# Index load merged into one transfer; interaction-sum stages, ScalarE evacuation order and top-MLP waits rearranged in the DLRM tower kernel

A Trainium2 kernel in raw Bass, reviewed for correctness before it was run.

## The reference

~~~python
import numpy as np
import jax
import jax.numpy as jnp
def _softmax(x, axis=-1):
    return jax.nn.softmax(x, axis=axis)
def _gelu(x):
    return jax.nn.gelu(x, approximate=True)
def _silu(x):
    return jax.nn.silu(x)
def _sigmoid(x):
    return jax.nn.sigmoid(x)
def _layernorm(x, axis=-1, eps=1e-05):
    m = jnp.mean(x, axis=axis, keepdims=True)
    v = jnp.var(x, axis=axis, keepdims=True)
    return (x - m) / jnp.sqrt(v + eps)
def _scatter_add(tgt, idx, src, axis=0):
    return tgt.at[idx].add(src)
def _segment_sum(src, seg, n):
    return jax.ops.segment_sum(src, seg, n)
kernel_name = 'mk_dlrm_tower_d1_rec_r8_920403'
def setup_inputs(seed: int=0):
    np.random.seed(seed)
    _w = jnp.asarray
    def _rec_inputs():
        import jax
        import jax.numpy as jnp
        _tk = jax.random.key(seed)
        dense_ctx = jax.random.normal(jax.random.fold_in(_tk, 190), (1024, 16), jnp.float32)
        ids = jnp.stack([jax.random.randint(jax.random.fold_in(_tk, 200 + f), (1024,), 0, v, jnp.int32) for f, v in enumerate([1000, 1250, 1000, 1250, 1000, 1250, 12500, 1000, 12500, 12500, 12500, 125000, 1250, 1000, 12500, 125000, 1250, 1250, 125000, 12500, 125000, 125000, 12500, 12500, 1250, 1000, 125000, 12500, 12500, 12500, 1000, 1250, 1000, 1000, 12500, 1250, 12500, 1250, 12500])], axis=1)
        tbl_0 = 0.05 * jax.random.normal(jax.random.fold_in(_tk, 500 + 0), (1000, 32), jnp.float32)
        tbl_1 = 0.05 * jax.random.normal(jax.random.fold_in(_tk, 500 + 1), (1250, 32), jnp.float32)
        tbl_2 = 0.05 * jax.random.normal(jax.random.fold_in(_tk, 500 + 2), (1000, 32), jnp.float32)
        tbl_3 = 0.05 * jax.random.normal(jax.random.fold_in(_tk, 500 + 3), (1250, 32), jnp.float32)
        tbl_4 = 0.05 * jax.random.normal(jax.random.fold_in(_tk, 500 + 4), (1000, 32), jnp.float32)
        tbl_5 = 0.05 * jax.random.normal(jax.random.fold_in(_tk, 500 + 5), (1250, 32), jnp.float32)
        tbl_6 = 0.05 * jax.random.normal(jax.random.fold_in(_tk, 500 + 6), (12500, 32), jnp.float32)
        tbl_7 = 0.05 * jax.random.normal(jax.random.fold_in(_tk, 500 + 7), (1000, 32), jnp.float32)
        tbl_8 = 0.05 * jax.random.normal(jax.random.fold_in(_tk, 500 + 8), (12500, 32), jnp.float32)
        tbl_9 = 0.05 * jax.random.normal(jax.random.fold_in(_tk, 500 + 9), (12500, 32), jnp.float32)
        tbl_10 = 0.05 * jax.random.normal(jax.random.fold_in(_tk, 500 + 10), (12500, 32), jnp.float32)
        tbl_11 = 0.05 * jax.random.normal(jax.random.fold_in(_tk, 500 + 11), (125000, 32), jnp.float32)
        tbl_12 = 0.05 * jax.random.normal(jax.random.fold_in(_tk, 500 + 12), (1250, 32), jnp.float32)
        tbl_13 = 0.05 * jax.random.normal(jax.random.fold_in(_tk, 500 + 13), (1000, 32), jnp.float32)
        tbl_14 = 0.05 * jax.random.normal(jax.random.fold_in(_tk, 500 + 14), (12500, 32), jnp.float32)
        tbl_15 = 0.05 * jax.random.normal(jax.random.fold_in(_tk, 500 + 15), (125000, 32), jnp.float32)
        tbl_16 = 0.05 * jax.random.normal(jax.random.fold_in(_tk, 500 + 16), (1250, 32), jnp.float32)
        tbl_17 = 0.05 * jax.random.normal(jax.random.fold_in(_tk, 500 + 17), (1250, 32), jnp.float32)
        tbl_18 = 0.05 * jax.random.normal(jax.random.fold_in(_tk, 500 + 18), (125000, 32), jnp.float32)
        tbl_19 = 0.05 * jax.random.normal(jax.random.fold_in(_tk, 500 + 19), (12500, 32), jnp.float32)
        tbl_20 = 0.05 * jax.random.normal(jax.random.fold_in(_tk, 500 + 20), (125000, 32), jnp.float32)
        tbl_21 = 0.05 * jax.random.normal(jax.random.fold_in(_tk, 500 + 21), (125000, 32), jnp.float32)
        tbl_22 = 0.05 * jax.random.normal(jax.random.fold_in(_tk, 500 + 22), (12500, 32), jnp.float32)
        tbl_23 = 0.05 * jax.random.normal(jax.random.fold_in(_tk, 500 + 23), (12500, 32), jnp.float32)
        tbl_24 = 0.05 * jax.random.normal(jax.random.fold_in(_tk, 500 + 24), (1250, 32), jnp.float32)
        tbl_25 = 0.05 * jax.random.normal(jax.random.fold_in(_tk, 500 + 25), (1000, 32), jnp.float32)
        tbl_26 = 0.05 * jax.random.normal(jax.random.fold_in(_tk, 500 + 26), (125000, 32), jnp.float32)
        tbl_27 = 0.05 * jax.random.normal(jax.random.fold_in(_tk, 500 + 27), (12500, 32), jnp.float32)
        tbl_28 = 0.05 * jax.random.normal(jax.random.fold_in(_tk, 500 + 28), (12500, 32), jnp.float32)
        tbl_29 = 0.05 * jax.random.normal(jax.random.fold_in(_tk, 500 + 29), (12500, 32), jnp.float32)
        tbl_30 = 0.05 * jax.random.normal(jax.random.fold_in(_tk, 500 + 30), (1000, 32), jnp.float32)
        tbl_31 = 0.05 * jax.random.normal(jax.random.fold_in(_tk, 500 + 31), (1250, 32), jnp.float32)
        tbl_32 = 0.05 * jax.random.normal(jax.random.fold_in(_tk, 500 + 32), (1000, 32), jnp.float32)
        tbl_33 = 0.05 * jax.random.normal(jax.random.fold_in(_tk, 500 + 33), (1000, 32), jnp.float32)
        tbl_34 = 0.05 * jax.random.normal(jax.random.fold_in(_tk, 500 + 34), (12500, 32), jnp.float32)
        tbl_35 = 0.05 * jax.random.normal(jax.random.fold_in(_tk, 500 + 35), (1250, 32), jnp.float32)
        tbl_36 = 0.05 * jax.random.normal(jax.random.fold_in(_tk, 500 + 36), (12500, 32), jnp.float32)
        tbl_37 = 0.05 * jax.random.normal(jax.random.fold_in(_tk, 500 + 37), (1250, 32), jnp.float32)
        tbl_38 = 0.05 * jax.random.normal(jax.random.fold_in(_tk, 500 + 38), (12500, 32), jnp.float32)
        _rk = jax.random.fold_in(_tk, 7)
        W_top1 = 0.0693375 * jax.random.normal(jax.random.fold_in(_tk, 801), (208, 512), jnp.float32)
        W_top2 = 0.0441942 * jax.random.normal(jax.random.fold_in(_tk, 802), (512, 256), jnp.float32)
        W_top3 = 0.0625 * jax.random.normal(jax.random.fold_in(_tk, 803), (256, 1), jnp.float32)
        b_top1 = jnp.zeros((512,), jnp.float32)
        b_top2 = jnp.zeros((256,), jnp.float32)
        return (dense_ctx, ids, tbl_0, tbl_1, tbl_2, tbl_3, tbl_4, tbl_5, tbl_6, tbl_7, tbl_8, tbl_9, tbl_10, tbl_11, tbl_12, tbl_13, tbl_14, tbl_15, tbl_16, tbl_17, tbl_18, tbl_19, tbl_20, tbl_21, tbl_22, tbl_23, tbl_24, tbl_25, tbl_26, tbl_27, tbl_28, tbl_29, tbl_30, tbl_31, tbl_32, tbl_33, tbl_34, tbl_35, tbl_36, tbl_37, tbl_38, W_top1, b_top1, W_top2, b_top2, W_top3)
    dense_ctx, ids, tbl_0, tbl_1, tbl_2, tbl_3, tbl_4, tbl_5, tbl_6, tbl_7, tbl_8, tbl_9, tbl_10, tbl_11, tbl_12, tbl_13, tbl_14, tbl_15, tbl_16, tbl_17, tbl_18, tbl_19, tbl_20, tbl_21, tbl_22, tbl_23, tbl_24, tbl_25, tbl_26, tbl_27, tbl_28, tbl_29, tbl_30, tbl_31, tbl_32, tbl_33, tbl_34, tbl_35, tbl_36, tbl_37, tbl_38, W_top1, b_top1, W_top2, b_top2, W_top3 = _rec_inputs()
    def _L0_rec_setup():
        import jax, jax.numpy as jnp
        import numpy as np
        LAYER_SIZES = (128, 128)
        def _cin_layer(h0, h, W):
            F0, Fi = (h0.shape[1], h.shape[1])
            K = W.shape[1]
            Wr = W.reshape(F0, Fi, K)
            return jnp.einsum('bid,bjd,ijk->bkd', h0, h, Wr)
        key = jax.random.key(seed)
        k1, k2, k3 = jax.random.split(key, 3)
        B, F0, D = (256, 39, 32)
        F1 = LAYER_SIZES[0] // 2
        x = jax.random.normal(k1, (B, F0, D), dtype=jnp.float32)
        W1 = jax.random.normal(k2, (F0 * F0, LAYER_SIZES[0]), dtype=jnp.float32) * 0.05
        W2 = jax.random.normal(k3, (F0 * F1, LAYER_SIZES[1]), dtype=jnp.float32) * 0.05
        return {'x': x, 'W1': W1, 'W2': W2}
    _L0_rec_all = _L0_rec_setup()
    _L0_rec_in = {k: v for k, v in _L0_rec_all.items() if k in ('W1', 'W2')}
    del _L0_rec_all
    return {'dense_ctx': dense_ctx, 'ids': ids, 'tbl_0': tbl_0, 'tbl_1': tbl_1, 'tbl_2': tbl_2, 'tbl_3': tbl_3, 'tbl_4': tbl_4, 'tbl_5': tbl_5, 'tbl_6': tbl_6, 'tbl_7': tbl_7, 'tbl_8': tbl_8, 'tbl_9': tbl_9, 'tbl_10': tbl_10, 'tbl_11': tbl_11, 'tbl_12': tbl_12, 'tbl_13': tbl_13, 'tbl_14': tbl_14, 'tbl_15': tbl_15, 'tbl_16': tbl_16, 'tbl_17': tbl_17, 'tbl_18': tbl_18, 'tbl_19': tbl_19, 'tbl_20': tbl_20, 'tbl_21': tbl_21, 'tbl_22': tbl_22, 'tbl_23': tbl_23, 'tbl_24': tbl_24, 'tbl_25': tbl_25, 'tbl_26': tbl_26, 'tbl_27': tbl_27, 'tbl_28': tbl_28, 'tbl_29': tbl_29, 'tbl_30': tbl_30, 'tbl_31': tbl_31, 'tbl_32': tbl_32, 'tbl_33': tbl_33, 'tbl_34': tbl_34, 'tbl_35': tbl_35, 'tbl_36': tbl_36, 'tbl_37': tbl_37, 'tbl_38': tbl_38, 'W_top1': W_top1, 'b_top1': b_top1, 'W_top2': W_top2, 'b_top2': b_top2, 'W_top3': W_top3, 'L0_rec_W1': _L0_rec_in['W1'], 'L0_rec_W2': _L0_rec_in['W2']}
def reference(dense_ctx, ids, tbl_0, tbl_1, tbl_2, tbl_3, tbl_4, tbl_5, tbl_6, tbl_7, tbl_8, tbl_9, tbl_10, tbl_11, tbl_12, tbl_13, tbl_14, tbl_15, tbl_16, tbl_17, tbl_18, tbl_19, tbl_20, tbl_21, tbl_22, tbl_23, tbl_24, tbl_25, tbl_26, tbl_27, tbl_28, tbl_29, tbl_30, tbl_31, tbl_32, tbl_33, tbl_34, tbl_35, tbl_36, tbl_37, tbl_38, W_top1, b_top1, W_top2, b_top2, W_top3, L0_rec_W1, L0_rec_W2):
    import jax
    import jax.numpy as jnp
    def _L0_rec_ref(x, W1, W2):
        import jax, jax.numpy as jnp
        import numpy as np
        LAYER_SIZES = (128, 128)
        def _cin_layer(h0, h, W):
            F0, Fi = (h0.shape[1], h.shape[1])
            K = W.shape[1]
            Wr = W.reshape(F0, Fi, K)
            return jnp.einsum('bid,bjd,ijk->bkd', h0, h, Wr)
        conv1 = _cin_layer(x, x, W1)
        half = LAYER_SIZES[0] // 2
        hidden1 = conv1[:, :half, :]
        final1 = conv1[:, half:, :]
        conv2 = _cin_layer(x, hidden1, W2)
        final = jnp.concatenate([final1, conv2], axis=1)
        return jnp.sum(final, axis=2)
    e = jnp.stack([tbl_0[ids[:, 0]], tbl_1[ids[:, 1]], tbl_2[ids[:, 2]], tbl_3[ids[:, 3]], tbl_4[ids[:, 4]], tbl_5[ids[:, 5]], tbl_6[ids[:, 6]], tbl_7[ids[:, 7]], tbl_8[ids[:, 8]], tbl_9[ids[:, 9]], tbl_10[ids[:, 10]], tbl_11[ids[:, 11]], tbl_12[ids[:, 12]], tbl_13[ids[:, 13]], tbl_14[ids[:, 14]], tbl_15[ids[:, 15]], tbl_16[ids[:, 16]], tbl_17[ids[:, 17]], tbl_18[ids[:, 18]], tbl_19[ids[:, 19]], tbl_20[ids[:, 20]], tbl_21[ids[:, 21]], tbl_22[ids[:, 22]], tbl_23[ids[:, 23]], tbl_24[ids[:, 24]], tbl_25[ids[:, 25]], tbl_26[ids[:, 26]], tbl_27[ids[:, 27]], tbl_28[ids[:, 28]], tbl_29[ids[:, 29]], tbl_30[ids[:, 30]], tbl_31[ids[:, 31]], tbl_32[ids[:, 32]], tbl_33[ids[:, 33]], tbl_34[ids[:, 34]], tbl_35[ids[:, 35]], tbl_36[ids[:, 36]], tbl_37[ids[:, 37]], tbl_38[ids[:, 38]]], axis=1)
    z = _L0_rec_ref(e, L0_rec_W1, L0_rec_W2)
    z = z.reshape(z.shape[0], -1)
    h = jnp.concatenate([z, dense_ctx], axis=1)
    h = jnp.maximum(h @ W_top1 + b_top1, 0.0)
    h = jnp.maximum(h @ W_top2 + b_top2, 0.0)
    y = h @ W_top3
    return y
_drawn_inputs = setup_inputs
def setup_inputs(seed=0):
    import zlib
    import numpy as np
    out = dict(_drawn_inputs(seed))
    spreads = {'b_top1': (0.0, 0.1), 'b_top2': (0.0, 0.1)}
    factors = {'tbl_0': 4.72,
     'tbl_1': 4.817,
     'tbl_2': 5.017,
     'tbl_3': 5.077,
     'tbl_4': 4.972,
     'tbl_5': 4.535,
     'tbl_6': 4.74,
     'tbl_7': 4.555,
     'tbl_8': 4.862,
     'tbl_9': 4.891,
     'tbl_10': 5.114,
     'tbl_11': 4.502,
     'tbl_12': 4.843,
     'tbl_13': 4.784,
     'tbl_14': 4.585,
     'tbl_15': 4.842,
     'tbl_16': 4.228,
     'tbl_17': 4.638,
     'tbl_18': 4.751,
     'tbl_19': 4.992,
     'tbl_20': 4.816,
     'tbl_21': 4.96,
     'tbl_22': 5.052,
     'tbl_23': 5.058,
     'tbl_24': 4.701,
     'tbl_25': 4.993,
     'tbl_26': 4.906,
     'tbl_27': 4.706,
     'tbl_28': 4.801,
     'tbl_29': 4.986,
     'tbl_30': 4.305,
     'tbl_31': 4.84,
     'tbl_32': 5.011,
     'tbl_33': 4.374,
     'tbl_34': 4.546,
     'tbl_35': 4.991,
     'tbl_36': 5.071,
     'tbl_37': 4.662,
     'tbl_38': 4.751,
     'L0_rec_W2': 5.649}
    for name, (base, spread) in spreads.items():
        noise = np.random.default_rng([zlib.crc32(name.encode()), seed]).standard_normal(out[name].shape)
        drawn = base * np.exp(spread * noise) if base else spread * noise
        out[name] = jnp.asarray(drawn.astype(out[name].dtype))
    for name, factor in factors.items():
        out[name] = (out[name] * factor).astype(out[name].dtype)
    return out
~~~

## The kernel before

This version passed the check below.

~~~python
from contextlib import ExitStack
import numpy as np
import concourse.bass as bass
from concourse import mybir
from concourse.alu_op_type import AluOpType as ALU
F32 = mybir.dt.float32
BF16 = mybir.dt.bfloat16
ACT = mybir.ActivationFunctionType
B, F, D = 1024, 39, 32
K1, K2 = 128, 128
H = K1 // 2
DENSE = 16
TOP1, TOP2 = 512, 256
P = 128
Q = P // D
RPAIR = 8
NPAIR = B // (Q * RPAIR)
A = P // (Q * RPAIR)
GATHERS = -(-F // A)
FPAD = GATHERS * A
ROW_SLOTS = 6
XH_SLOTS = 8
RBLK = RPAIR // 2
NB = RBLK * P
GROUPS = 3
GF = GROUPS * F
SHIFTS = [4, 3]
RIGHTS = len(SHIFTS)
LEFTS = max(SHIFTS)
CHUNKS = sum(SHIFTS)
SHIFT_ROWS = 120
QF = Q * F
GRAM = H + F
GRUN = [3, 3, 2]
QUARTERS = 4
QPAIRS = NPAIR // QUARTERS
NQ = B // QUARTERS
I2 = -(-F // 2)
LOW = D
LOW_STEPS = LOW // 4
HIGH_STEPS = -(-(F - LOW) // 2)
KEPT_STEPS = LOW_STEPS + HIGH_STEPS
GATHER_BOUND = 5
LEAD = 2
M1, M2 = TOP1 // P, TOP2 // P
def pair_fields(p, s):
    g, i = np.divmod(np.arange(GF), F)
    return (i + s) % F, (i + CHUNKS * g + sum(SHIFTS[:p + 1]) - 1) % F
def kept_places():
    low = [(LOW * (i % 4), i // 4, i) for i in range(LOW)]
    high = [(H * ((i - LOW) % 2), LOW_STEPS + (i - LOW) // 2, i) for i in range(LOW, F)]
    return low + high
def one_hot():
    out = np.zeros((3 * F, 1 + RIGHTS, P), np.float32)
    arrays = [np.arange(P) % F] + [pair_fields(p, 0)[1] for p in range(RIGHTS)]
    for n, field in enumerate(arrays):
        for part in range(3):
            out[part * F + field, n, np.arange(len(field))] = 1.0
    return out
def dlrm_tower(nc, ids, starts, table, one_hot_sel, identity, w1_pairs, w1_mirrored, w1_kept, w1_kept_mirrored,
               w2, w_top1, b_top1,
               w_top2, b_top2, w_top3, dense_t, out):
    with ExitStack() as ctx:
        def sb(name, shape, dt=F32):
            return ctx.enter_context(nc.sbuf_tensor(name, shape, dt))
        def pb(name, shape):
            return ctx.enter_context(nc.psum_tensor(name, shape, F32))
        def sem(name):
            return ctx.enter_context(nc.semaphore(name))
        ids_raw = sb("ids_raw", [P, NPAIR, GATHERS], mybir.dt.int32)
        field_start = sb("field_start", [P, GATHERS], mybir.dt.int32)
        idx = sb("idx", [P, NPAIR, GATHERS], mybir.dt.int32)
        rows = sb("rows", [P, ROW_SLOTS, GATHERS, D])
        xh = sb("xh", [P, XH_SLOTS, RPAIR, H + FPAD])
        rest = sb("rest", [P, RPAIR, F])
        parts = sb("parts", [P, 2, RPAIR, 3, F], BF16)
        xt = sb("xt", [3 * F, 2, 2, NB], BF16)
        left = sb("left", [P, 2, LEFTS, 2, NB])
        prod = sb("prod", [GF, CHUNKS, 2, NB])
        h1t = sb("h1t", [P, 2, NB])
        xdiag = sb("xdiag", [P, 2, RPAIR, Q, F])
        gh = sb("gh", [P, I2, QPAIRS, Q, RPAIR])
        gx = sb("gx", [P, KEPT_STEPS, QPAIRS, Q, RPAIR])
        sel = sb("sel", [3 * F, 1 + RIGHTS, P], BF16)
        ident = sb("ident", [P, P])
        ident_b = sb("ident_b", [P, P], BF16)
        w1s = sb("w1s", [GF, CHUNKS, H])
        w2s = sb("w2s", [P, I2, K2])
        w1k = sb("w1k", [P, KEPT_STEPS, K1 - H])
        w1k_a = sb("w1k_a", [P, KEPT_STEPS, K1 - H])
        w1k_b = sb("w1k_b", [P, KEPT_STEPS, K1 - H])
        wt1a = sb("wt1a", [K2, TOP1])
        wt1b = sb("wt1b", [H + DENSE, TOP1])
        wt2 = sb("wt2", [P, M1, TOP2])
        wt3 = sb("wt3", [P, M2])
        bt1 = sb("bt1", [P, M1])
        bt2 = sb("bt2", [P, M2])
        z2 = sb("z2", [K2, NQ])
        z1 = sb("z1", [H + DENSE, QUARTERS, NQ])
        t1 = sb("t1", [P, M1, NQ])
        t2 = sb("t2", [P, M2, NQ])
        y = sb("y", [1, NQ])
        stage = gh[:].rearrange("p i j q r -> p (i j q r)")
        sel_raw = stage[0:3 * F, 0:(1 + RIGHTS) * P].rearrange("p (n m) -> p n m", m=P)
        w1a = stage[0:GF, NB:NB + CHUNKS * H].rearrange("p (c k) -> p c k", k=H)
        w1b = stage[0:GF, 2 * NB:2 * NB + CHUNKS * H].rearrange("p (c k) -> p c k", k=H)
        ps_left = pb("ps_left", [P, 2, NB])
        ps_right = pb("ps_right", [P, 2, NB])
        ps_main = pb("ps_main", [P, NB])
        ps_turn = pb("ps_turn", [P, NB])
        ps_gram = pb("ps_gram", [P, 2, NB])
        ps_turn_b = ps_turn[:].bitcast(BF16)
        ids_in = sem("ids_in")
        consts_in = sem("consts_in")
        weights_in = sem("weights_in")
        idx_ready = sem("idx_ready")
        gathered = [sem(f"gathered{n}") for n in range(ROW_SLOTS)]
        out_done = sem("out_done")
        diag_zeroed = sem("diag_zeroed")
        sel_ready = sem("sel_ready")
        ident_ready = sem("ident_ready")
        w1_added = sem("w1_added")
        w1_ready = sem("w1_ready")
        gx_zeroed = sem("gx_zeroed")
        w1k_ready = sem("w1k_ready")
        x_turned = sem("x_turned")
        part1_ready = sem("part1_ready")
        rest_ready = sem("rest_ready")
        part2_ready = sem("part2_ready")
        part3_ready = sem("part3_ready")
        xt_in_psum = sem("xt_in_psum")
        xt_ready = sem("xt_ready")
        diag_ready = sem("diag_ready")
        left_in_psum = sem("left_in_psum")
        left_ready = sem("left_ready")
        shifted = [[sem(f"shifted{n}_{blk}") for blk in range(2)] for n in range(2)]
        right_in_psum = sem("right_in_psum")
        prod_ready = sem("prod_ready")
        prod_used = sem("prod_used")
        h1t_ready = sem("h1t_ready")
        h1_turned = sem("h1_turned")
        h1_ready = sem("h1_ready")
        bank_full = sem("bank_full")
        bank_read = sem("bank_read")
        block = ctx.enter_context(nc.Block())
        order = []
        for j in range(NPAIR + 1):
            here = [("gram", j, k) for k in range(len(GRUN))] if j < NPAIR else []
            if j and j % QPAIRS == 0:
                quarter = j // QPAIRS - 1
                stages = [[("sum2", quarter), ("sum1", quarter)], [("top1", quarter, m) for m in range(M1)],
                          [("top2", quarter, m) for m in range(M2)], [("top3", quarter)]]
                here = sum((stages[n] + here[n:n + 1] for n in range(len(stages))), [])
            order += here
        use = {what: n for n, what in enumerate(order)}
        weights = [(w2s[:], w2), (w1k_a[:], w1_kept), (w1k_b[:], w1_kept_mirrored),
                   (wt1a[:], w_top1[H:H + K2]), (wt1b[0:H], w_top1[0:H]), (wt1b[H:H + DENSE], w_top1[H + K2:]),
                   (wt2[:], w_top2), (wt3[:], w_top3), (bt1[:], b_top1), (bt2[:], b_top2),
                   (z1[H:H + DENSE].rearrange("d a b -> d (a b)"), dense_t)]
        @block.sync
        def _(sp):
            sp.dma_start(ids_raw[:], ids).then_inc(ids_in, 16)
            sp.dma_start(field_start[:], starts).then_inc(ids_in, 16)
            for dst, src in ((ident[:], identity), (sel_raw, one_hot_sel), (w1a, w1_pairs), (w1b, w1_mirrored)):
                sp.dma_start(dst, src).then_inc(consts_in, 16)
            for j in range(NPAIR):
                if j >= 1:
                    for dst, src in weights[2 * j - 2:2 * j]:
                        sp.dma_start(dst, src).then_inc(weights_in, 16)
                sp.wait_ge(left_ready, j + 1)
                if j >= 2:
                    sp.wait_ge(prod_ready, 2 * RIGHTS * (j - 1))
                for blk in range(2):
                    for s in range(1, LEFTS):
                        sp.dma_start(left[0:SHIFT_ROWS, j % 2, s, blk], left[s:s + SHIFT_ROWS, j % 2, 0, blk])\
                          .then_inc(shifted[j % 2][blk], 16)
        @block.gpsimd
        def _(pool):
            pool.wait_ge(idx_ready, 1)
            for j in range(NPAIR):
                slot = j % ROW_SLOTS
                if j >= ROW_SLOTS:
                    pool.wait_ge(x_turned, j - ROW_SLOTS + 1)
                for g in range(GATHERS):
                    nc.gpsimd.indirect_dma_start(
                        rows[:, slot, g, :], None, table,
                        bass.IndirectOffsetOnAxis(ap=idx[:, j, g:g + 1], axis=0)).then_inc(gathered[slot], 16)
        @block.vector
        def _(dve):
            dve.wait_ge(ids_in, 32)
            nc.vector.tensor_tensor(idx[:], ids_raw[:], field_start[:].unsqueeze(1).broadcast_to([P, NPAIR, GATHERS]),
                                    ALU.add).then_inc(idx_ready, 1)
            nc.vector.memset(xdiag[:], 0.0).then_inc(diag_zeroed, 1)
            nc.vector.memset(gx[D:H, LOW_STEPS:], 0.0).then_inc(gx_zeroed, 1)
            dve.wait_ge(consts_in, 64)
            nc.vector.tensor_tensor(w1s[:], w1a, w1b, ALU.add).then_inc(w1_added, 1)
            dve.wait_ge(w1_added, 1)
            nc.vector.tensor_copy(w1s[0:F, SHIFTS[0] - 1, :], w1a[0:F, SHIFTS[0] - 1, :]).then_inc(w1_ready, 1)
            def turn_pair(j):
                slot = j % ROW_SLOTS
                dve.wait_ge(gathered[slot], 16 * GATHERS * (j // ROW_SLOTS + 1))
                if j >= XH_SLOTS:
                    dve.wait_ge(bank_full, use["gram", j - XH_SLOTS, 2] + 1)
                nc.vector.transpose(xh[:, j % XH_SLOTS, :, H:].rearrange("p r (g a) -> p g r a", a=A),
                                    rows[:, slot].rearrange("p g (r a) -> p g r a", a=A)).then_inc(x_turned, 1)
            def split_pair(j):
                x = xh[:, j % XH_SLOTS, :, H:GRAM]
                if j >= 2:
                    dve.wait_ge(xt_in_psum, j - 1)
                dve.wait_ge(x_turned, j + 1)
                nc.vector.tensor_copy(parts[:, j % 2, :, 0, :], x).then_inc(part1_ready, 1)
                dve.wait_ge(part1_ready, j + 1)
                nc.vector.tensor_tensor(rest[:], x, parts[:, j % 2, :, 0, :], ALU.subtract).then_inc(rest_ready, 1)
                dve.wait_ge(rest_ready, j + 1)
                nc.vector.tensor_copy(parts[:, j % 2, :, 1, :], rest[:]).then_inc(part2_ready, 1)
                dve.wait_ge(part2_ready, j + 1)
                nc.vector.tensor_tensor(parts[:, j % 2, :, 2, :], rest[:], parts[:, j % 2, :, 1, :],
                                        ALU.subtract).then_inc(part3_ready, 1)
            def products(j, p, blk):
                n = (RIGHTS * j + p) * 2 + blk
                c = sum(SHIFTS[:p])
                ns = SHIFTS[p]
                if p == 0:
                    dve.wait_ge(left_ready, j + 1)
                    dve.wait_ge(shifted[j % 2][blk], 16 * (LEFTS - 1) * (j // 2 + 1))
                dve.wait_ge(right_in_psum, n + 1)
                if j >= 1:
                    dve.wait_ge(prod_used, RIGHTS * (j - 1) + p + 1)
                nc.vector.tensor_tensor(prod[:, c:c + ns, blk, :],
                                        ps_right[0:GF, n % 2, :].unsqueeze(1).broadcast_to([GF, ns, NB]),
                                        left[0:GF, j % 2, 0:ns, blk, :], ALU.mult).then_inc(prod_ready, 1)
            for j in range(-LEAD, NPAIR):
                if j + LEAD < GATHER_BOUND:
                    turn_pair(j + LEAD)
                    split_pair(j + LEAD)
                if j == QPAIRS - 1:
                    dve.wait_ge(weights_in, 16 * len(weights))
                    nc.vector.tensor_tensor(w1k[:], w1k_a[:], w1k_b[:], ALU.add).then_inc(w1k_ready, 1)
                for p in range(RIGHTS):
                    if p == 1 and GATHER_BOUND <= j + LEAD + 1 < NPAIR:
                        turn_pair(j + LEAD + 1)
                        split_pair(j + LEAD + 1)
                    if 0 <= j + 1 < NPAIR:
                        for blk in range(2):
                            products(j + 1, p, blk)
        @block.scalar
        def _(act):
            act.wait_ge(consts_in, 64)
            nc.scalar.copy(ident_b[:], ident[:]).then_inc(ident_ready, 1)
            nc.scalar.copy(sel[:], sel_raw).then_inc(sel_ready, 1)
            def move_xt(j):
                act.wait_ge(xt_in_psum, j + 1)
                nc.scalar.copy(xt[:, j % 2].rearrange("p a b -> p (a b)"),
                               ps_turn_b[0:3 * F, 0:2 * NB]).then_inc(xt_ready, 1)
            def make_diag(j):
                if j >= 2:
                    act.wait_ge(bank_full, use["gram", j - 2, 2] + 1)
                if j == 0:
                    act.wait_ge(diag_zeroed, 1)
                act.wait_ge(x_turned, j + 1)
                for q in range(Q):
                    at = slice(q * D, (q + 1) * D)
                    done = nc.scalar.copy(xdiag[at, j % 2, :, q, :],
                                          xh[at, j % XH_SLOTS, :, H:GRAM])
                done.then_inc(diag_ready, 1)
            def move_left(j):
                act.wait_ge(left_in_psum, j + 1)
                if j >= 2:
                    act.wait_ge(prod_ready, 2 * RIGHTS * (j - 1))
                    for blk in range(2):
                        act.wait_ge(shifted[j % 2][blk], 16 * (LEFTS - 1) * (j // 2))
                nc.scalar.copy(left[:, j % 2, 0], ps_left[:]).then_inc(left_ready, 1)
            def move_h1t(j):
                act.wait_ge(prod_used, RIGHTS * (j + 1))
                if j >= 2:
                    act.wait_ge(h1_turned, j - 1)
                nc.scalar.copy(h1t[:, j % 2, :], ps_main[:]).then_inc(h1t_ready, 1)
            def move_h1(j):
                act.wait_ge(h1_turned, j + 1)
                if j >= XH_SLOTS:
                    act.wait_ge(bank_full, use["gram", j - XH_SLOTS, 2] + 1)
                dst = xh[:, j % XH_SLOTS, :, 0:H].rearrange("p (b r) k -> p r b k", b=2)
                nc.scalar.copy(dst, ps_turn[:].rearrange("p (r b k) -> p r b k", r=RBLK, b=2)).then_inc(h1_ready, 1)
            def move_gram(j, k):
                c = use["gram", j, k]
                quarter = j // QPAIRS
                if quarter == 0:
                    act.wait_ge(w1_ready, 1)
                    act.wait_ge(gx_zeroed, 1)
                else:
                    act.wait_ge(bank_full, use["sum1", quarter - 1] + 1)
                act.wait_ge(bank_full, c + 1)
                r = slice(sum(GRUN[:k]), sum(GRUN[:k + 1]))
                src = ps_gram[:, c % 2, 0:GRUN[k] * QF].rearrange("j (r q i) -> j i q r", r=GRUN[k], q=Q)
                for odd in range(2):
                    n = len(range(odd, F, 2))
                    nc.scalar.copy(gh[odd * H:(odd + 1) * H, 0:n, j % QPAIRS, :, r], src[0:H, odd::2])
                for a in range(4):
                    nc.scalar.copy(gx[a * LOW:(a + 1) * LOW, 0:LOW_STEPS, j % QPAIRS, :, r], src[H:H + LOW, a:LOW:4])
                for odd in range(2):
                    n = len(range(LOW + odd, F, 2))
                    last = nc.scalar.copy(gx[odd * H:odd * H + F, LOW_STEPS:LOW_STEPS + n, j % QPAIRS, :, r],
                                          src[H:GRAM, LOW + odd::2])
                last.then_inc(bank_read, 1)
            def move_sums(quarter):
                c = use["sum2", quarter]
                act.wait_ge(bank_full, c + 1)
                nc.scalar.copy(z2[:], ps_gram[:, c % 2, 0:NQ]).then_inc(bank_read, 1)
                act.wait_ge(bank_full, c + 2)
                for half in range(2):
                    last = nc.scalar.copy(z1[0:K1 - H, quarter, half * P:(half + 1) * P],
                                          ps_gram[half * H:(half + 1) * H, (c + 1) % 2, 0:P])
                last.then_inc(bank_read, 1)
            def move_top(stage, quarter, count, dst, bias):
                if quarter == 0:
                    act.wait_ge(weights_in, 16 * len(weights))
                for m in range(count):
                    c = use[stage, quarter, m]
                    act.wait_ge(bank_full, c + 1)
                    nc.scalar.activation(dst[:, m, :], ps_gram[:, c % 2, 0:NQ], ACT.Relu,
                                         bias=bias[:, m:m + 1]).then_inc(bank_read, 1)
            def give_y(quarter):
                c = use["top3", quarter]
                act.wait_ge(bank_full, c + 1)
                if quarter >= 1:
                    act.wait_ge(out_done, 16 * quarter)
                nc.scalar.copy(y[:], ps_gram[0:1, c % 2, 0:NQ]).then_inc(bank_read, 1)
                act.wait_ge(bank_read, c + 1)
                act.dma_start(out[quarter * NQ:(quarter + 1) * NQ, :].rearrange("b o -> o b"), y[:])\
                   .then_inc(out_done, 16)
            for j in range(-LEAD, NPAIR + 2):
                gram_now = 0 <= j - 1 < NPAIR
                tail_now = (j - 1) % QPAIRS == 0 and j - 1 > 0
                quarter = (j - 1) // QPAIRS - 1
                if gram_now:
                    move_h1(j - 1)
                if 0 <= j < NPAIR:
                    make_diag(j)
                if j + LEAD < NPAIR:
                    move_xt(j + LEAD)
                if tail_now:
                    move_sums(quarter)
                if gram_now:
                    move_gram(j - 1, 0)
                if tail_now:
                    move_top("top1", quarter, M1, t1, bt1)
                if gram_now:
                    move_gram(j - 1, 1)
                if j + LEAD < NPAIR:
                    move_left(j + LEAD)
                if tail_now:
                    move_top("top2", quarter, M2, t2, bt2)
                if 0 <= j < NPAIR:
                    move_h1t(j)
                if gram_now:
                    move_gram(j - 1, 2)
                if tail_now:
                    give_y(quarter)
            act.wait_ge(out_done, 16 * QUARTERS)
        @block.tensor
        def _(pe):
            def turn_x(j):
                pe.wait_ge(part3_ready, j + 1)
                if j >= 1:
                    pe.wait_ge(xt_ready, j)
                if j >= LEAD + 1:
                    pe.wait_ge(h1_ready, j - LEAD)
                for r in range(RPAIR):
                    last = nc.tensor.transpose(ps_turn_b[0:3 * F, r * P:(r + 1) * P],
                                               parts[:, j % 2, r].rearrange("p a f -> p (a f)"), ident_b[:])
                last.then_inc(xt_in_psum, 1)
            def spread_left(j):
                pe.wait_ge(xt_ready, j + 1)
                if j >= 1:
                    pe.wait_ge(left_ready, j)
                for blk in range(2):
                    last = nc.tensor.matmul(ps_left[:, blk, :], sel[:, 0, :], xt[:, j % 2, blk, :],
                                            start=True, stop=True)
                last.then_inc(left_in_psum, 1)
            def spread_right(j, p, blk):
                n = (RIGHTS * j + p) * 2 + blk
                if n >= 2:
                    pe.wait_ge(prod_ready, n - 1)
                nc.tensor.matmul(ps_right[:, n % 2, :], sel[:, 1 + p, :], xt[:, j % 2, blk, :],
                                 start=True, stop=True).then_inc(right_in_psum, 1)
            def contract(j, p):
                if j == 0:
                    pe.wait_ge(w1_ready, 1)
                if p == 0 and j >= 1:
                    pe.wait_ge(h1t_ready, j)
                pe.wait_ge(prod_ready, (RIGHTS * j + p) * 2 + 2)
                for c in range(sum(SHIFTS[:p]), sum(SHIFTS[:p + 1])):
                    for blk in range(2):
                        last = nc.tensor.matmul(ps_main[blk * H:(blk + 1) * H, :], w1s[:, c, :], prod[:, c, blk, :],
                                                start=(c == 0), stop=(c == CHUNKS - 1))
                last.then_inc(prod_used, 1)
            def turn_h1(j):
                pe.wait_ge(h1t_ready, j + 1)
                pe.wait_ge(xt_ready, min(j + LEAD + 1, NPAIR))
                if j >= 1:
                    pe.wait_ge(h1_ready, j)
                for r in range(RBLK):
                    last = nc.tensor.transpose(ps_turn[:, r * P:(r + 1) * P], h1t[:, j % 2, r * P:(r + 1) * P],
                                               ident[:])
                last.then_inc(h1_turned, 1)
            def grams(j, k):
                c = use["gram", j, k]
                if k == 0:
                    pe.wait_ge(h1_ready, j + 1)
                    pe.wait_ge(diag_ready, j + 1)
                if c >= 2:
                    pe.wait_ge(bank_read, c - 1)
                for n in range(GRUN[k]):
                    r = sum(GRUN[:k]) + n
                    last = nc.tensor.matmul(ps_gram[0:GRAM, c % 2, n * QF:(n + 1) * QF],
                                            xh[:, j % XH_SLOTS, r, 0:GRAM],
                                            xdiag[:, j % 2, r].rearrange("p q i -> p (q i)"),
                                            start=True, stop=True)
                last.then_inc(bank_full, 1)
            def sums(quarter):
                c = use["sum2", quarter]
                if quarter == 0:
                    pe.wait_ge(weights_in, 16 * len(weights))
                pe.wait_ge(bank_read, c)
                for n in range(I2):
                    of = slice(0, P if 2 * n + 1 < F else H)
                    last = nc.tensor.matmul(ps_gram[:, c % 2, 0:NQ], w2s[of, n, :],
                                            gh[of, n].rearrange("k j q r -> k (j q r)"),
                                            start=(n == 0), stop=(n == I2 - 1))
                last.then_inc(bank_full, 1)
                if quarter == 0:
                    pe.wait_ge(w1k_ready, 1)
                for n in range(KEPT_STEPS):
                    of = slice(0, P if n < LOW_STEPS else F if n == KEPT_STEPS - 1 else H + F)
                    for half in range(2):
                        last = nc.tensor.matmul(ps_gram[half * H:(half + 1) * H, (c + 1) % 2, 0:P], w1k[of, n, :],
                                                gx[of, n, half * QPAIRS // 2:(half + 1) * QPAIRS // 2]
                                                .rearrange("k j q r -> k (j q r)"),
                                                start=(n == 0), stop=(n == KEPT_STEPS - 1))
                last.then_inc(bank_full, 1)
            def top(stage, quarter, m, operands):
                c = use[stage, quarter, m] if m is not None else use[stage, quarter]
                pe.wait_ge(bank_read, c - 1)
                rows_out = P if m is not None else 1
                for n, (w, x) in enumerate(operands):
                    last = nc.tensor.matmul(ps_gram[0:rows_out, c % 2, 0:NQ], w, x,
                                            start=(n == 0), stop=(n == len(operands) - 1))
                last.then_inc(bank_full, 1)
            def top1(quarter):
                pe.wait_ge(bank_read, use["sum1", quarter] + 1)
                for m in range(M1):
                    at = slice(m * P, (m + 1) * P)
                    top("top1", quarter, m, [(wt1a[:, at], z2[:]), (wt1b[:, at], z1[:, quarter, :])])
            def top2(quarter):
                pe.wait_ge(bank_read, use["top1", quarter, M1 - 1] + 1)
                for m in range(M2):
                    top("top2", quarter, m, [(wt2[:, k, m * P:(m + 1) * P], t1[:, k, :]) for k in range(M1)])
            def top3(quarter):
                pe.wait_ge(bank_read, use["top2", quarter, M2 - 1] + 1)
                top("top3", quarter, None, [(wt3[:, k:k + 1], t2[:, k, :]) for k in range(M2)])
            pe.wait_ge(ident_ready, 1)
            pe.wait_ge(sel_ready, 1)
            for j in range(-LEAD, NPAIR + 2):
                feed = 0 <= j + 1 < NPAIR
                main = 0 <= j < NPAIR
                gram_now = 0 <= j - 1 < NPAIR
                tail_now = (j - 1) % QPAIRS == 0 and j - 1 > 0
                quarter = (j - 1) // QPAIRS - 1
                if gram_now:
                    turn_h1(j - 1)
                if main:
                    contract(j, 0)
                if feed:
                    spread_right(j + 1, 0, 0)
                if j + LEAD < NPAIR:
                    turn_x(j + LEAD)
                if feed:
                    spread_right(j + 1, 0, 1)
                if tail_now:
                    sums(quarter)
                if gram_now:
                    grams(j - 1, 0)
                if tail_now:
                    top1(quarter)
                if gram_now:
                    grams(j - 1, 1)
                if j + LEAD < NPAIR:
                    spread_left(j + LEAD)
                if tail_now:
                    top2(quarter)
                if main:
                    contract(j, 1)
                if feed:
                    spread_right(j + 1, 1, 0)
                    spread_right(j + 1, 1, 1)
                if gram_now:
                    grams(j - 1, 2)
                if tail_now:
                    top3(quarter)
def kernel(**inputs):
    from concourse import bacc
    from concourse.bass_utils import run_bass_kernel_spmd
    nc = bacc.Bacc("TRN2", target_bir_lowering=False, num_devices=1)
    arrays = {}
    def give(name, a):
        a = np.ascontiguousarray(a)
        arrays[name] = a
        return nc.dram_tensor(name, a.shape, mybir.dt.from_np(a.dtype), kind="ExternalInput").ap()
    tables = [np.asarray(inputs[f"tbl_{f}"]) for f in range(F)]
    fields = np.minimum(np.arange(FPAD), F - 1)
    ids = np.asarray(inputs["ids"])[:, fields].reshape(NPAIR, Q, RPAIR, GATHERS, A)
    ids = ids.transpose(1, 2, 4, 0, 3).reshape(P, NPAIR, GATHERS)
    start = np.concatenate([[0], np.cumsum([len(t) for t in tables])]).astype(np.int32)[fields]
    start = np.tile(start.reshape(GATHERS, A).T, (Q * RPAIR, 1))
    w1 = np.asarray(inputs["L0_rec_W1"]).reshape(F, F, K1)
    forward = np.zeros((GF, CHUNKS, H), w1.dtype)
    mirrored = np.zeros((GF, CHUNKS, H), w1.dtype)
    for p in range(RIGHTS):
        for s in range(SHIFTS[p]):
            i, j = pair_fields(p, s)
            c = sum(SHIFTS[:p]) + s
            forward[:, c], mirrored[:, c] = w1[i, j, 0:H], w1[j, i, 0:H]
    forward[(GROUPS - 1) * F:, sum(SHIFTS[:RIGHTS - 1])] = 0
    mirrored[(GROUPS - 1) * F:, sum(SHIFTS[:RIGHTS - 1])] = 0
    w2 = np.asarray(inputs["L0_rec_W2"]).reshape(F, H, K2)
    w2_rows = np.zeros((P, I2, K2), w2.dtype)
    for odd in range(2):
        n = len(range(odd, F, 2))
        w2_rows[odd * H:(odd + 1) * H, :n] = w2[odd::2].transpose(1, 0, 2)
    kept = np.zeros((2, P, KEPT_STEPS, K1 - H), w1.dtype)
    for at, n, i in kept_places():
        kept[0, at:at + i + 1, n] = w1[i, :i + 1, H:]
        kept[1, at:at + i, n] = w1[:i, i, H:]
    out = nc.dram_tensor("out", (B, 1), F32, kind="ExternalOutput").ap()
    dlrm_tower(
        nc, give("ids", ids), give("starts", start), give("table", np.concatenate(tables)), give("one_hot", one_hot()), give("identity", np.eye(P, dtype=np.float32)),
        give("w1_pairs", forward), give("w1_mirrored", mirrored),
        give("w1_kept", kept[0]), give("w1_kept_mirrored", kept[1]), give("w2", w2_rows),
        give("w_top1", np.asarray(inputs["W_top1"])),
        give("b_top1", np.asarray(inputs["b_top1"]).reshape(M1, P).T),
        give("w_top2", np.asarray(inputs["W_top2"]).reshape(M1, P, TOP2).transpose(1, 0, 2)),
        give("b_top2", np.asarray(inputs["b_top2"]).reshape(M2, P).T),
        give("w_top3", np.asarray(inputs["W_top3"]).reshape(M2, P).T),
        give("dense_t", np.asarray(inputs["dense_ctx"]).T), out)
    return run_bass_kernel_spmd(nc, [arrays], core_ids=[0]).results[0]["out"]
~~~

## The change

The change shortens start-up by packing the per-field table offsets behind the ids, so that one DMA and one semaphore step feed the index add. At each quarter boundary the kept-field sums now come before the second-layer sums. ScalarE does its `h1` move before it empties the third Gram bank of the previous pair and gives out `y`, so TensorE gets its next operand sooner. The top MLP waits for each operand's own producer instead of for a whole stage, so matmuls whose operands are already there can start early.

~~~diff
--- before.py
+++ after.py
@@ -56,9 +56,9 @@
     for n, field in enumerate(arrays):
         for part in range(3):
             out[part * F + field, n, np.arange(len(field))] = 1.0
     return out
-def dlrm_tower(nc, ids, starts, table, one_hot_sel, identity, w1_pairs, w1_mirrored, w1_kept, w1_kept_mirrored,
+def dlrm_tower(nc, ids, table, one_hot_sel, identity, w1_pairs, w1_mirrored, w1_kept, w1_kept_mirrored,
                w2, w_top1, b_top1,
                w_top2, b_top2, w_top3, dense_t, out):
     with ExitStack() as ctx:
         def sb(name, shape, dt=F32):
@@ -66,10 +66,9 @@
         def pb(name, shape):
             return ctx.enter_context(nc.psum_tensor(name, shape, F32))
         def sem(name):
             return ctx.enter_context(nc.semaphore(name))
-        ids_raw = sb("ids_raw", [P, NPAIR, GATHERS], mybir.dt.int32)
-        field_start = sb("field_start", [P, GATHERS], mybir.dt.int32)
+        ids_raw = sb("ids_raw", [P, NPAIR + 1, GATHERS], mybir.dt.int32)
         idx = sb("idx", [P, NPAIR, GATHERS], mybir.dt.int32)
         rows = sb("rows", [P, ROW_SLOTS, GATHERS, D])
         xh = sb("xh", [P, XH_SLOTS, RPAIR, H + FPAD])
         rest = sb("rest", [P, RPAIR, F])
@@ -147,9 +146,9 @@
         for j in range(NPAIR + 1):
             here = [("gram", j, k) for k in range(len(GRUN))] if j < NPAIR else []
             if j and j % QPAIRS == 0:
                 quarter = j // QPAIRS - 1
-                stages = [[("sum2", quarter), ("sum1", quarter)], [("top1", quarter, m) for m in range(M1)],
+                stages = [[("kept", quarter), ("sum2", quarter)], [("top1", quarter, m) for m in range(M1)],
                           [("top2", quarter, m) for m in range(M2)], [("top3", quarter)]]
                 here = sum((stages[n] + here[n:n + 1] for n in range(len(stages))), [])
             order += here
         use = {what: n for n, what in enumerate(order)}
@@ -159,9 +158,8 @@
                    (z1[H:H + DENSE].rearrange("d a b -> d (a b)"), dense_t)]
         @block.sync
         def _(sp):
             sp.dma_start(ids_raw[:], ids).then_inc(ids_in, 16)
-            sp.dma_start(field_start[:], starts).then_inc(ids_in, 16)
             for dst, src in ((ident[:], identity), (sel_raw, one_hot_sel), (w1a, w1_pairs), (w1b, w1_mirrored)):
                 sp.dma_start(dst, src).then_inc(consts_in, 16)
             for j in range(NPAIR):
                 if j >= 1:
@@ -186,10 +184,10 @@
                         rows[:, slot, g, :], None, table,
                         bass.IndirectOffsetOnAxis(ap=idx[:, j, g:g + 1], axis=0)).then_inc(gathered[slot], 16)
         @block.vector
         def _(dve):
-            dve.wait_ge(ids_in, 32)
-            nc.vector.tensor_tensor(idx[:], ids_raw[:], field_start[:].unsqueeze(1).broadcast_to([P, NPAIR, GATHERS]),
+            dve.wait_ge(ids_in, 16)
+            nc.vector.tensor_tensor(idx[:], ids_raw[:, 0:NPAIR], ids_raw[:, NPAIR:].broadcast_to([P, NPAIR, GATHERS]),
                                     ALU.add).then_inc(idx_ready, 1)
             nc.vector.memset(xdiag[:], 0.0).then_inc(diag_zeroed, 1)
             nc.vector.memset(gx[D:H, LOW_STEPS:], 0.0).then_inc(gx_zeroed, 1)
             dve.wait_ge(consts_in, 64)
@@ -287,9 +285,9 @@
                 if quarter == 0:
                     act.wait_ge(w1_ready, 1)
                     act.wait_ge(gx_zeroed, 1)
                 else:
-                    act.wait_ge(bank_full, use["sum1", quarter - 1] + 1)
+                    act.wait_ge(bank_full, use["sum2", quarter - 1] + 1)
                 act.wait_ge(bank_full, c + 1)
                 r = slice(sum(GRUN[:k]), sum(GRUN[:k + 1]))
                 src = ps_gram[:, c % 2, 0:GRUN[k] * QF].rearrange("j (r q i) -> j i q r", r=GRUN[k], q=Q)
                 for odd in range(2):
@@ -302,16 +300,16 @@
                     last = nc.scalar.copy(gx[odd * H:odd * H + F, LOW_STEPS:LOW_STEPS + n, j % QPAIRS, :, r],
                                           src[H:GRAM, LOW + odd::2])
                 last.then_inc(bank_read, 1)
             def move_sums(quarter):
-                c = use["sum2", quarter]
+                c = use["kept", quarter]
                 act.wait_ge(bank_full, c + 1)
-                nc.scalar.copy(z2[:], ps_gram[:, c % 2, 0:NQ]).then_inc(bank_read, 1)
-                act.wait_ge(bank_full, c + 2)
                 for half in range(2):
                     last = nc.scalar.copy(z1[0:K1 - H, quarter, half * P:(half + 1) * P],
-                                          ps_gram[half * H:(half + 1) * H, (c + 1) % 2, 0:P])
+                                          ps_gram[half * H:(half + 1) * H, c % 2, 0:P])
                 last.then_inc(bank_read, 1)
+                act.wait_ge(bank_full, c + 2)
+                nc.scalar.copy(z2[:], ps_gram[:, (c + 1) % 2, 0:NQ]).then_inc(bank_read, 1)
             def move_top(stage, quarter, count, dst, bias):
                 if quarter == 0:
                     act.wait_ge(weights_in, 16 * len(weights))
                 for m in range(count):
@@ -333,8 +331,12 @@
                 tail_now = (j - 1) % QPAIRS == 0 and j - 1 > 0
                 quarter = (j - 1) // QPAIRS - 1
                 if gram_now:
                     move_h1(j - 1)
+                if 0 <= j - 2 < NPAIR:
+                    move_gram(j - 2, 2)
+                if (j - 2) % QPAIRS == 0 and j - 2 > 0:
+                    give_y((j - 2) // QPAIRS - 1)
                 if 0 <= j < NPAIR:
                     make_diag(j)
                 if j + LEAD < NPAIR:
                     move_xt(j + LEAD)
@@ -351,12 +353,9 @@
                 if tail_now:
                     move_top("top2", quarter, M2, t2, bt2)
                 if 0 <= j < NPAIR:
                     move_h1t(j)
-                if gram_now:
-                    move_gram(j - 1, 2)
-                if tail_now:
-                    give_y(quarter)
+            give_y(QUARTERS - 1)
             act.wait_ge(out_done, 16 * QUARTERS)
         @block.tensor
         def _(pe):
             def turn_x(j):
@@ -417,48 +416,47 @@
                                             xdiag[:, j % 2, r].rearrange("p q i -> p (q i)"),
                                             start=True, stop=True)
                 last.then_inc(bank_full, 1)
             def sums(quarter):
-                c = use["sum2", quarter]
+                c = use["kept", quarter]
                 if quarter == 0:
                     pe.wait_ge(weights_in, 16 * len(weights))
+                    pe.wait_ge(w1k_ready, 1)
                 pe.wait_ge(bank_read, c)
-                for n in range(I2):
-                    of = slice(0, P if 2 * n + 1 < F else H)
-                    last = nc.tensor.matmul(ps_gram[:, c % 2, 0:NQ], w2s[of, n, :],
-                                            gh[of, n].rearrange("k j q r -> k (j q r)"),
-                                            start=(n == 0), stop=(n == I2 - 1))
-                last.then_inc(bank_full, 1)
-                if quarter == 0:
-                    pe.wait_ge(w1k_ready, 1)
                 for n in range(KEPT_STEPS):
                     of = slice(0, P if n < LOW_STEPS else F if n == KEPT_STEPS - 1 else H + F)
                     for half in range(2):
-                        last = nc.tensor.matmul(ps_gram[half * H:(half + 1) * H, (c + 1) % 2, 0:P], w1k[of, n, :],
+                        last = nc.tensor.matmul(ps_gram[half * H:(half + 1) * H, c % 2, 0:P], w1k[of, n, :],
                                                 gx[of, n, half * QPAIRS // 2:(half + 1) * QPAIRS // 2]
                                                 .rearrange("k j q r -> k (j q r)"),
                                                 start=(n == 0), stop=(n == KEPT_STEPS - 1))
                 last.then_inc(bank_full, 1)
-            def top(stage, quarter, m, operands):
-                c = use[stage, quarter, m] if m is not None else use[stage, quarter]
+                for n in range(I2):
+                    of = slice(0, P if 2 * n + 1 < F else H)
+                    last = nc.tensor.matmul(ps_gram[:, (c + 1) % 2, 0:NQ], w2s[of, n, :],
+                                            gh[of, n].rearrange("k j q r -> k (j q r)"),
+                                            start=(n == 0), stop=(n == I2 - 1))
+                last.then_inc(bank_full, 1)
+            def top(what, rows_out, operands):
+                c = use[what]
                 pe.wait_ge(bank_read, c - 1)
-                rows_out = P if m is not None else 1
-                for n, (w, x) in enumerate(operands):
+                for n, (w, x, made_by) in enumerate(operands):
+                    if use[made_by] >= c - 1:
+                        pe.wait_ge(bank_read, use[made_by] + 1)
                     last = nc.tensor.matmul(ps_gram[0:rows_out, c % 2, 0:NQ], w, x,
                                             start=(n == 0), stop=(n == len(operands) - 1))
                 last.then_inc(bank_full, 1)
             def top1(quarter):
-                pe.wait_ge(bank_read, use["sum1", quarter] + 1)
                 for m in range(M1):
                     at = slice(m * P, (m + 1) * P)
-                    top("top1", quarter, m, [(wt1a[:, at], z2[:]), (wt1b[:, at], z1[:, quarter, :])])
+                    top(("top1", quarter, m), P, [(wt1b[:, at], z1[:, quarter, :], ("kept", quarter)),
+                                                  (wt1a[:, at], z2[:], ("sum2", quarter))])
             def top2(quarter):
-                pe.wait_ge(bank_read, use["top1", quarter, M1 - 1] + 1)
                 for m in range(M2):
-                    top("top2", quarter, m, [(wt2[:, k, m * P:(m + 1) * P], t1[:, k, :]) for k in range(M1)])
+                    top(("top2", quarter, m), P, [(wt2[:, k, m * P:(m + 1) * P], t1[:, k, :], ("top1", quarter, k))
+                                                  for k in range(M1)])
             def top3(quarter):
-                pe.wait_ge(bank_read, use["top2", quarter, M2 - 1] + 1)
-                top("top3", quarter, None, [(wt3[:, k:k + 1], t2[:, k, :]) for k in range(M2)])
+                top(("top3", quarter), 1, [(wt3[:, k:k + 1], t2[:, k, :], ("top2", quarter, k)) for k in range(M2)])
             pe.wait_ge(ident_ready, 1)
             pe.wait_ge(sel_ready, 1)
             for j in range(-LEAD, NPAIR + 2):
                 feed = 0 <= j + 1 < NPAIR
@@ -511,8 +509,9 @@
     ids = np.asarray(inputs["ids"])[:, fields].reshape(NPAIR, Q, RPAIR, GATHERS, A)
     ids = ids.transpose(1, 2, 4, 0, 3).reshape(P, NPAIR, GATHERS)
     start = np.concatenate([[0], np.cumsum([len(t) for t in tables])]).astype(np.int32)[fields]
     start = np.tile(start.reshape(GATHERS, A).T, (Q * RPAIR, 1))
+    ids = np.concatenate([ids, start[:, None]], axis=1)
     w1 = np.asarray(inputs["L0_rec_W1"]).reshape(F, F, K1)
     forward = np.zeros((GF, CHUNKS, H), w1.dtype)
     mirrored = np.zeros((GF, CHUNKS, H), w1.dtype)
     for p in range(RIGHTS):
@@ -532,9 +531,9 @@
         kept[0, at:at + i + 1, n] = w1[i, :i + 1, H:]
         kept[1, at:at + i, n] = w1[:i, i, H:]
     out = nc.dram_tensor("out", (B, 1), F32, kind="ExternalOutput").ap()
     dlrm_tower(
-        nc, give("ids", ids), give("starts", start), give("table", np.concatenate(tables)), give("one_hot", one_hot()), give("identity", np.eye(P, dtype=np.float32)),
+        nc, give("ids", ids), give("table", np.concatenate(tables)), give("one_hot", one_hot()), give("identity", np.eye(P, dtype=np.float32)),
         give("w1_pairs", forward), give("w1_mirrored", mirrored),
         give("w1_kept", kept[0]), give("w1_kept_mirrored", kept[1]), give("w2", w2_rows),
         give("w_top1", np.asarray(inputs["W_top1"])),
         give("b_top1", np.asarray(inputs["b_top1"]).reshape(M1, P).T),
~~~

## The check

The check is the build for the chip, then a run in the instruction-level simulator with its race detector on. The run must end, and the outputs must be finite and agree with the reference within bounds. The ways it can end:

A. it passes
B. a data race: two accesses to the same memory (SBUF, PSUM or DRAM) that nothing orders, a PSUM bank conflict among them
C. a semaphore race: a wait that different increments can meet, or an increment or clear that is not ordered with a wait and can change what the wait sees
D. deadlock or hang: instructions wait on each other for ever, whether the build finds the cycle, the simulator stops, or the run times out
E. NaN or inf turns up in an output or on the way
F. wrong values: finite, but they differ from the reference by more than the check allows
G. a read of memory that was never written or still holds another tile's data, or an access out of bounds
H. the build refuses the kernel: no space, an operand or instruction that the hardware rules do not allow, or a check of the builder such as low-precision accumulation
I. the chip stops the program with an error

## The review, before the run

**Use numbering against ScalarE order.** `bank_read` is only meaningful if ScalarE empties banks in `order`.
- Around pair 8, `order` is kept 24, sum2 25, gram(8,0) 26, top1 27–30, gram(8,1) 31, top2 32–33, gram(8,2) 34, top3 35, gram(9,0) 36.
- ScalarE trip 9 does gram(7,2), the sums, gram(8,0), top1, gram(8,1) and top2. Trip 10 does gram(8,2), `give_y(0)` and then gram(9,0), which is the same order.
- `move_gram(j - 2, 2)` runs for j = 2..33, so all 32 pairs are covered.
- The in-loop `give_y` fires at j = 10, 18 and 26. The call after the loop covers quarter 3, for which j = 34 never comes.

**Deadlock from the postponed evacuation.** ScalarE now needs `h1_turned` from `turn_h1(J-1)` before it reads gram(J-2,2).
- Between `grams(J-2,2)` and `turn_h1(J-1)`, TensorE can only run `top3`. Its `pe.wait_ge(bank_read, c - 1)` covers uses up to top2's second block, which was read in trip J-1.
- `turn_h1(J-1)` needs `h1t_ready`, `xt_ready` and `h1_ready` from trip J-1 only.
- `sums` waits for `bank_read >= c`, which includes gram(J-2,2). `turn_h1(J-1)` stands earlier in the same TensorE trip, so there is no cycle.
- In trip 33 `move_h1` is skipped and gram(31,2) comes first.

**PSUM banks.** Both banks of `ps_gram` alternate by `c % 2`.
- gram(J-1,0) waits for gram(J-2,1). gram(J-1,1) waits for the postponed gram(J-2,2).
- kept and sum2 start only after every earlier use has been read.
- ScalarE reads kept from bank c while sum2 fills bank c+1.
- The two kept halves lie in different quadrants, so their `start` flags do not clear each other. The Trainium skill's page on PSUM gives the clearing extent as bank by quadrant.

**Per-operand waits in `top`.** Uses up to c-2 are covered by `bank_read >= c - 1`; later ones get their own wait. The last quarter is the tight case, with kept 123, sum2 124, top1 125–128, top2 129–130 and top3 131.
- top1 block 0 waits 124 for `z1`, then 125 for `z2`.
- top2 block 0 waits 128 for the first three `t1` blocks, then 129 for the fourth.
- top3 waits 130, then 131.
- A wait inside an open accumulation group is harmless, since ScalarE needs only a `bank_full` that has already been given.

**gh and gx reuse.** Later quarters wait for `use["sum2", quarter - 1] + 1`. sum2 is now the second of the two, so this covers the kept reads of `gx` and the sum2 reads of `gh`. First-quarter guards `w1_ready` and `gx_zeroed` remain. `w1k_ready` now precedes the kept matmuls; VectorE gives it at its j = 7 without needing those sums.

**z1, z2, t1, t2, y.** Rewrites in a later quarter follow `bank_full` counts given after the earlier readers. `give_y` waits for the previous output DMA, and for its own copy before issuing the next.

**Packed ids.** The host joins [128,32,10] int32 with [128,1,10] int32. The single DMA adds 16, matching `dve.wait_ge(ids_in, 16)`. `ids_raw[:, NPAIR:]` keeps its unit dimension and is broadcast over 32 pairs, as the unsqueezed AP was. Row numbers stay near 1.2 million, below 2^24, so the VectorE add is exact. Both inputs start at partition 0.

**Other checks.** The parameter list and the call both drop `starts`. No `sum1` key is left. SBUF use is about 198 KB per partition, practically unchanged. fp32 matmuls remain, and only the order of top1's two terms differs.

The place that deserves least trust is the postponed gram(J-2,2) next to `sums` and `top3`. The counts above close it. A small doubt remains over `broadcast_to` on a sliced unit dimension.

A 91%, B 2%, C 1%, D 2%, E 0.5%, F 1%, G 0.5%, H 1.5%, I 0.5%

Forecast: A

## The result

The version passed the check.

## Which parts matter

Each of these was run through the same check:

- the change without its part at lines 337 to 432 (from `if 0 <= j < NPAIR:`) of the kernel before: deadlocked ("DeadlockException: Deadlock detected! / simulate(): machine quiescent with 43 timeline(s) still parked — deadlock: /   core 0 I-155: parked on SemWait { wait: SyncWait { sync_type: semaphore, id: 127, ant_name: Some("left_ready"), wait_mode: sem_ge_imm, wait_value: Some(12), wait_reg: None }, receive_overhead_ns: 0 }")

## Why

**Numbering and evacuation order.** `bank_read` is a plain count, so ScalarE must empty banks in the sequence of `order`. Around the first quarter boundary the uses are gram(7,2) 23, kept 24, sum2 25, gram(8,0) 26, top1 27–30, gram(8,1) 31, top2 32–33, gram(8,2) 34 and top3 35. ScalarE's trip 9 runs from gram(7,2) through top2. Trip 10 then runs `move_gram(j - 2, 2)` for pair 8 and `give_y`. The two sequences agree.

**What the partial run decides.** It drops the changes at lines 337 to 432, which cover both the postponed `move_gram` and the line `c = use["kept", quarter]` in `sums`. The old line `c = use["sum2", quarter]` comes back, while `order` keeps its new sequence, so c is 25 instead of 24.

The hang then follows in code order:
- By trip 8 TensorE has filled, and ScalarE has emptied, uses 0 to 23. Both counts stand at 24.
- In trip 9 TensorE enters `sums` and parks on `pe.wait_ge(bank_read, c)` with c = 25, before any matmul of the sums.
- In the same trip ScalarE reaches `move_sums`, where c is 24, and parks on `act.wait_ge(bank_full, c + 1)`, again 25.
- The missing `bank_full` stands after TensorE's wait, and the missing `bank_read` stands after ScalarE's.

The tool message fits. `left_ready` reaches 12 in `move_left(11)`, which ScalarE's trip 9 reaches only after `move_sums`. SyncE's `sp.wait_ge(left_ready, j + 1)` at j = 11 is the wait for 12 that can be parked, so it is a victim, not the cause.

**The postponed evacuation.** In trip J ScalarE runs `move_h1(J-1)` and then gram(J-2,2). TensorE runs `turn_h1(J-1)` before `sums` and `grams`, and that call asks for nothing from the postponed read. `sums` waits for `bank_read >= 24` in quarter 0, which includes gram(7,2), and ScalarE gives that before `move_sums`. Had `move_gram(j - 2, 2)` been placed after `move_sums`, TensorE would wait for that read and ScalarE for the sums. This was not run.

**The output tail.** The in-loop `give_y` fires at j = 10, 18 and 26. The last trip is 33, so quarter 3 needs the call after the loop. Without it, `act.wait_ge(out_done, 16 * QUARTERS)` would lack one output DMA. Not run.

**Per-operand waits.** `bank_read >= c - 1` covers uses up to c-2, and `if use[made_by] >= c - 1:` adds a wait for a later producer. In the last quarter top2 block 0 is use 129. It waits 128, then 129 for the fourth `t1` block, whose use is 128. With `>` in place of `>=` that wait would vanish and the block could be read before ScalarE wrote it. Not run.

**gh and gx reuse.** sum2 is the second of the two sums now, so `use["sum2", quarter - 1] + 1` covers the kept reads of `gx` and the sum2 reads of `gh`.

**Packed ids.** One DMA adds 16, and `dve.wait_ge(ids_in, 16)` asks for 16.

**Not settled.** The partial run hangs on the numbering in `sums`, so it does not test the postponed `move_gram` by itself. Of the two runs, only the full pass vouches for that and for the per-operand waits; the partial run carried the packed ids but hung before any output. Nothing shown measures whether the new order is faster.

## On a chip

Nothing shown ran on a chip, so any gain in time is open. The Trainium skill's page on PSUM says two engines on one bank and quadrant at once raise an error there; the code's `bank_full` and `bank_read` waits keep `ps_gram` clear of that.

## The review in hindsight

The forecast of A was right. The deciding step was writing out `order` with numbers around pair 8 and setting ScalarE's trips 9 and 10 beside it. The check that `sums` waits for `bank_read >= c`, "which includes gram(J-2,2)", with `turn_h1(J-1)` earlier in the same TensorE trip, closed the cycle that looked most likely. The partial run shows how thin that margin is: with c one higher, the same wait never ends.

The review named the postponed gram(J-2,2) beside `sums` and `top3` as the least trusted place. That is the region of the part whose absence deadlocked, though that hang comes from the numbering in `sums` and not from the postponed read.

One figure is off. "Row numbers stay near 1.2 million" is wrong: six tables of 125000, fourteen of 12500, ten of 1250 and nine of 1000 rows give 946500. The conclusion stands, since this is still below 2^24.

## What to carry to other kernels

When two engines share banks through running counts, number every use and check that the filler, the emptier and the list that defines the numbers changed together. In the partial run one stage name left stale raised a wait from 24 to 25, and both engines stood still. The parked wait a deadlock message prints may be a victim: find which call would raise that semaphore, and what stands before it in its engine's code.
